# Sorting network: one continuous lagged schedule of the two column groups, with TensorE and ScalarE turns re-sequenced to match

A Trainium2 kernel in raw Bass, reviewed for correctness before it was run.

## The reference

~~~python
import numpy as np
import jax
import jax.numpy as jnp
def _softmax(x, axis=-1):
    return jax.nn.softmax(x, axis=axis)
def _gelu(x):
    return jax.nn.gelu(x, approximate=True)
def _silu(x):
    return jax.nn.silu(x)
def _sigmoid(x):
    return jax.nn.sigmoid(x)
def _layernorm(x, axis=-1, eps=1e-05):
    m = jnp.mean(x, axis=axis, keepdims=True)
    v = jnp.var(x, axis=axis, keepdims=True)
    return (x - m) / jnp.sqrt(v + eps)
def _scatter_add(tgt, idx, src, axis=0):
    return tgt.at[idx].add(src)
def _segment_sum(src, seg, n):
    return jax.ops.segment_sum(src, seg, n)
kernel_name = 'mk_gnn_resnorm_d1_gnn_r8_cb563f'
def setup_inputs(seed: int=0):
    np.random.seed(seed)
    _w = jnp.asarray
    def _rec_inputs():
        import jax
        import jax.numpy as jnp
        _gk = jax.random.key(seed)
        x = -0.0008691 + 1 * jax.random.normal(jax.random.fold_in(_gk, 1), (12500, 128), jnp.float32)
        _s = jax.random.randint(jax.random.fold_in(_gk, 2), (100000,), 0, 12500, jnp.int32)
        _d = jax.random.randint(jax.random.fold_in(_gk, 3), (100000,), 0, 12500, jnp.int32)
        _loop = jnp.arange(12500, dtype=jnp.int32)
        src = jnp.concatenate([_s, _d, _loop])
        dst = jnp.concatenate([_d, _s, _loop])
        _o = jnp.argsort(dst, stable=True)
        src = src[_o]
        dst = dst[_o]
        return (x, src, dst)
    x, src, dst = _rec_inputs()
    def _L0_gnn_setup():
        import jax, jax.numpy as jnp
        import numpy as np
        N_NODES = 1250
        N_EDGES = 80000
        D_IN = 128
        D_OUT = 128
        key = jax.random.key(seed)
        ks = jax.random.split(key, 8)
        x = jax.random.normal(ks[0], (N_NODES, D_IN), dtype=jnp.float32)
        edge_index = jax.random.randint(ks[1], (2, N_EDGES), 0, N_NODES, dtype=jnp.int64)
        batch = jnp.zeros((N_NODES,), dtype=jnp.int64)
        s_in = 1.0 / np.sqrt(D_IN)
        s_out = 1.0 / np.sqrt(D_OUT)
        W_lin = jax.random.uniform(ks[2], (D_OUT, D_IN), jnp.float32, -s_in, s_in)
        b_lin = jax.random.uniform(ks[3], (D_OUT,), jnp.float32, -s_in, s_in)
        W_gate = jax.random.uniform(ks[4], (1, D_IN), jnp.float32, -s_in, s_in)
        b_gate = jax.random.uniform(ks[5], (1,), jnp.float32, -s_in, s_in)
        W_out = jax.random.uniform(ks[6], (D_OUT, D_OUT), jnp.float32, -s_out, s_out)
        b_out = jax.random.uniform(ks[7], (D_OUT,), jnp.float32, -s_out, s_out)
        return {'x': x, 'edge_index': edge_index, 'batch': batch, 'W_lin': W_lin, 'b_lin': b_lin, 'W_gate': W_gate, 'b_gate': b_gate, 'W_out': W_out, 'b_out': b_out}
    _L0_gnn_all = _L0_gnn_setup()
    _L0_gnn_in = {k: v for k, v in _L0_gnn_all.items() if k in ('W_lin', 'b_lin', 'W_gate', 'b_gate', 'W_out', 'b_out')}
    del _L0_gnn_all
    return {'x': x, 'src': src, 'dst': dst, 'L0_gnn_W_lin': _L0_gnn_in['W_lin'], 'L0_gnn_b_lin': _L0_gnn_in['b_lin'], 'L0_gnn_W_gate': _L0_gnn_in['W_gate'], 'L0_gnn_b_gate': _L0_gnn_in['b_gate'], 'L0_gnn_W_out': _L0_gnn_in['W_out'], 'L0_gnn_b_out': _L0_gnn_in['b_out']}
def reference(x, src, dst, L0_gnn_W_lin, L0_gnn_b_lin, L0_gnn_W_gate, L0_gnn_b_gate, L0_gnn_W_out, L0_gnn_b_out):
    import jax
    import jax.numpy as jnp
    def _L0_gnn_ref(x, edge_index, batch, W_lin, b_lin, W_gate, b_gate, W_out, b_out):
        import jax, jax.numpy as jnp
        import numpy as np
        N_NODES = 1250
        N_EDGES = 80000
        D_IN = 128
        D_OUT = 128
        row, col = (edge_index[0], edge_index[1])
        n = x.shape[0]
        messages = x[col]
        gate = messages @ W_gate.T + b_gate
        h = messages @ W_lin.T + b_lin
        g = gate[:, 0]
        seg_max = jax.ops.segment_max(g, row, num_segments=n)
        e = jnp.exp(g - seg_max[row])
        denom = jax.ops.segment_sum(e, row, num_segments=n) + 1e-16
        attn = (e / denom[row])[:, None]
        pooled = jax.ops.segment_sum(attn * h, row, num_segments=n)
        return pooled @ W_out.T + b_out
    edge_index = jnp.stack([src, dst])
    batch0 = jnp.zeros((12500,), jnp.int32)
    x = _layernorm(x + _L0_gnn_ref(x, edge_index, batch0, L0_gnn_W_lin, L0_gnn_b_lin, L0_gnn_W_gate, L0_gnn_b_gate, L0_gnn_W_out, L0_gnn_b_out), axis=-1)
    return x
_drawn_inputs = setup_inputs
def setup_inputs(seed=0):
    import zlib
    import numpy as np
    out = dict(_drawn_inputs(seed))
    spreads = {}
    factors = {}
    for name, (base, spread) in spreads.items():
        noise = np.random.default_rng([zlib.crc32(name.encode()), seed]).standard_normal(out[name].shape)
        drawn = base * np.exp(spread * noise) if base else spread * noise
        out[name] = jnp.asarray(drawn.astype(out[name].dtype))
    for name, factor in factors.items():
        out[name] = (out[name] * factor).astype(out[name].dtype)
    return out
~~~

## The kernel before

This version passed the check below.

Parts that the change does not touch are left out, as marked.

~~~python
import numpy as np
import concourse.bass as bass
from concourse import mybir
from contextlib import ExitStack
F32 = mybir.dt.float32
BF16 = mybir.dt.bfloat16
I32 = mybir.dt.int32
ALU = mybir.AluOpType
ACT = mybir.ActivationFunctionType
AX = mybir.AxisListType
ENGINE = mybir.EngineType
P = 128
NODES, FEAT, EDGES = 12500, 128, 212500
BLOCKS = -(-NODES // P)
LAST_ROWS = NODES - (BLOCKS - 1) * P
DST_BITS, PLACE_BITS = 14, 8
BLOCK_SHIFT = DST_BITS + PLACE_BITS
KEY_BASE = 0x40000000
PAD_PLACE = 255
DST_MASK, PLACE_MASK = (1 << DST_BITS) - 1, (1 << PLACE_BITS) - 1
LAST_KEY = KEY_BASE | (BLOCKS - 1) << BLOCK_SHIFT | PAD_PLACE << DST_BITS
LOG_COLS, LOG_ROWS = 8, 7
BIG = 7
LOG_BIG = LOG_COLS + LOG_ROWS
LOG_KEYS = LOG_BIG + 3
BCOLS = 1 << LOG_COLS
COLS = BIG * BCOLS
KEYS = P * COLS
HALF = COLS // 2
BANK = 512
PARTS = [(0, 4), (4, 7)]
LAG = 2
MAIN_COLS = 1656
REST_ROWS, REST_COLS = 14, 38
PAD_AT = MAIN_COLS + REST_COLS
TAIL_ROWS = 16
LO, HI, HCOLS = 16, 7, 4
EDGE_COLS = 1696
HGROUPS = EDGE_COLS // HCOLS
T = 40
CHUNKS = 44
BATCH = 4
NB = T // BATCH
EARLY = T // 2
WIDTH = FEAT + 1
ROW = FEAT + 2
NODE_ROWS, NODE_COLS = 125, 100
GATE_COLS = 10
NEG = -1.0e30
GB = 7
GROUPS = BLOCKS // GB
# ... lines 52 to 58 left out
def graph_attention(nc, x, src, dst, w_lin, b_lin, w_gate, b_gate, w_out, b_out, out):
    check_shapes()
    with ExitStack() as ctx:
        def sb(name, shape, dt=F32):
            return ctx.enter_context(nc.sbuf_tensor(name, shape, dt))
        def sem(name):
            return ctx.enter_context(nc.semaphore(name))
        table = nc.dram_tensor("node_table", (NODES, ROW), F32).ap()
        skeys = nc.dram_tensor("sorted_keys", (1 + KEYS + TAIL_ROWS * P,), I32).ap()
# ... lines 68 to 130 left out
        def again(buf, k, width):
            return buf[:, k * HALF:k * HALF + GB * width].rearrange("p (c f) -> p c f", f=width)
        x_grp, y_grp, pooled = ([again(buf, k, FEAT) for k in range(2)] for buf in (rows_a, rows_b, turn_a))
        resid = [again(turn_b, k, FEAT) for k in range(2)]
        pooled_t = [arena[:, k * HALF:k * HALF + GB * P].rearrange("p (c f) -> p c f", f=P) for k in range(2)]
        free_at = 2 * T * ROW
# ... lines 137 to 149 left out
        bank = [ctx.enter_context(nc.psum_tensor(f"bank{k}", [P, 512], F32)) for k in range(8)]
# ... lines 151 to 157 left out
        def tile_ps(slot):
            return bank[slot // 2][:, (slot % 2) * 256:(slot % 2) * 256 + WIDTH]
        src_loaded, dst_loaded, x_loaded, weights_loaded = sem("src_loaded"), sem("dst_loaded"), sem("x_loaded"), sem("weights_loaded")
        iotas_ready, consts_ready = sem("iotas_ready"), sem("consts_ready")
# ... lines 162 to 165 left out
        bias_iota_ready, bias_split, bias_spread, bias_copied = sem("bias_iota_ready"), sem("bias_split"), sem("bias_spread"), sem("bias_copied")
        steps_done, turned, turn_copied = ([sem(f"{name}{g}") for g in range(2)] for name in ("steps_done", "turned", "turn_copied"))
        part_stored = [sem(f"part_stored{g}") for g in range(2)]
        blank_ready, sums_blank = sem("blank_ready"), sem("sums_blank")
# ... lines 170 to 172 left out
        rows_gathered = [sem(f"rows_gathered{k}") for k in range(2)]
        gather_buf_free, late_gathered = sem("gather_buf_free"), sem("late_gathered")
        gates_turned, run_max_done, tile_max_turned, carry_done, carry_turned = (
            sem("gates_turned"), sem("run_max_done"), sem("tile_max_turned"), sem("carry_done"), sem("carry_turned"))
        expo_done, expo_turned, weights_ready = sem("expo_done"), sem("expo_turned"), sem("weights_ready")
        spread_done, tiles_summed, sums_added = sem("spread_done"), sem("tiles_summed"), sem("sums_added")
        x_in = [sem(f"x_in{k}") for k in range(2)]
        dens_ready, pooled_ready, pooled_turned, pooled_copied, y_ready, y_used = (
            sem("dens_ready"), sem("pooled_ready"), sem("pooled_turned"), sem("pooled_copied"), sem("y_ready"), sem("y_used"))
        var_ready, std_ready, norm_ready, out_ready = sem("var_ready"), sem("std_ready"), sem("norm_ready"), sem("out_ready")
        normalised = sem("normalised")
        stored = [sem(f"stored{k}") for k in range(2)]
        to_cols, to_rows = {}, {}
        steps = LOG_COLS * (LOG_COLS - 1) // 2
        for k in range(LOG_COLS, LOG_KEYS + 1):
            steps += 1 + max(0, k - LOG_BIG)
            to_cols[k] = steps
            steps += min(k - LOG_COLS, LOG_ROWS)
            to_rows[k] = steps
            steps += LOG_COLS
        all_steps = steps
        turning = range(LOG_COLS + 1, LOG_KEYS + 1)
        def cols_of(g):
            return slice(PARTS[g][0] * BCOLS, PARTS[g][1] * BCOLS)
        def banks_of(k, back, g):
            lo, hi = PARTS[g][0] * BCOLS, PARTS[g][1] * BCOLS
            for n in range(2):
                at = lo + n * BANK
                yield bank[4 * back + 2 * g + n], at, min(BANK, hi - at), 4 * (k - LOG_COLS - 1) + 2 * back + n + 1
        def loop(engine, start, end):
            return nc.Fori(start, end, engines=[engine], hint_back_edge=True)
        block = ctx.enter_context(nc.Block())
        def group_of(a, g, parts):
            if parts == "whole":
                return a[bass.ds(g * GB * P, GB * P), :].rearrange("(c p) f -> p c f", p=P)
            if parts == "full":
                return a[g * GB * P:g * GB * P + (GB - 1) * P, :].rearrange("(c p) f -> p c f", p=P)
            return a[NODES - LAST_ROWS:NODES, :]
        @block.sync
        def _(sp):
            main, rest = slice(0, P * MAIN_COLS), slice(P * MAIN_COLS, EDGES)
            sp.dma_start(src_i[:, 0:MAIN_COLS], src[main].rearrange("(p n) -> p n", n=MAIN_COLS)).then_inc(src_loaded, 16)
            sp.wait_ge(blank_ready, 1)
# ... lines 216 to 225 left out
            def store_keys(g):
                sp.wait_ge(steps_done[g], all_steps)
                lo, hi = PARTS[g]
                sp.dma_start(skeys[1 + lo * P * BCOLS:1 + hi * P * BCOLS].rearrange("(b p c) -> p b c", p=P, c=BCOLS),
                             rows_a.ap().bitcast(I32)[:, cols_of(g)].rearrange("p (b c) -> p b c", c=BCOLS)).then_inc(part_stored[g], 16)
            def load_chunk(i, par):
                for shift in range(3):
# ... lines 233 to 246 left out
            load_chunk(CHUNKS - 1, 1)
            def load_x(g, par, last=False):
                if last:
                    sp.dma_start(x_grp[par][:, 0:GB - 1, :], group_of(x, g, "full")).then_inc(x_in[par], 16)
                    sp.dma_start(x_grp[par][0:LAST_ROWS, GB - 1, :], group_of(x, g, "rest")).then_inc(x_in[par], 16)
                else:
                    sp.dma_start(x_grp[par][:, :, :], group_of(x, g, "whole")).then_inc(x_in[par], 16)
            def store(g, par, last=False):
                sp.wait_ge(out_ready, g + 1)
                if last:
                    sp.dma_start(group_of(out, g, "full"), y_grp[par][:, 0:GB - 1, :]).then_inc(stored[par], 16)
                    sp.dma_start(group_of(out, g, "rest"), y_grp[par][0:LAST_ROWS, GB - 1, :]).then_inc(stored[par], 16)
                else:
                    sp.dma_start(group_of(out, g, "whole"), y_grp[par][:, :, :]).then_inc(stored[par], 16)
            def step(g, par, last=False):
                sp.wait_ge(y_used, g + 3)
                load_x(g + 2, par, last)
                store(g, par)
            load_x(0, 0)
            load_x(1, 1)
            with sp.Fori(0, GROUPS // 2 - 2) as j:
                step(2 * j, 0)
                step(2 * j + 1, 1)
            step(GROUPS - 4, 0)
            step(GROUPS - 3, 1, last=True)
            store(GROUPS - 2, 0)
            store(GROUPS - 1, 1, last=True)
            sp.wait_ge(stored[0], 16 * (GROUPS // 2))
            sp.wait_ge(stored[1], 16 * (GROUPS // 2 + 1))
            sp.wait_ge(table_stored, 16)
        @block.gpsimd
        def _(pool):
# ... lines 279 to 297 left out
            def gather(par, tiles, gathered):
                for t in tiles:
                    pool.indirect_dma_start(out=gathered_rows[par][:, t, :], out_offset=None, in_=table[:, :],
                                            in_offset=bass.IndirectOffsetOnAxis(ap=gather_at[par][:, t:t + 1], axis=0)
                                            ).then_inc(gathered, 16)
            def gather_chunks(j, last=False):
                for c in range(4):
                    par = c % 2
                    pool.wait_ge(prep_copied, 4 * j + (c + 1))
                    pool.wait_ge(gather_buf_free, 4 * j + (c + 1))
                    pool.nop(nofuse=True)
                    early = EARLY if last and c == 3 else T
                    gather(par, range(early), rows_gathered[par])
                    gather(par, range(early, T), late_gathered)
            with loop(ENGINE.Pool, 0, CHUNKS // 4 - 1) as j:
                gather_chunks(j)
            gather_chunks(CHUNKS // 4 - 1, last=True)
            def pool_group(g, par):
                if not (isinstance(g, int) and g < 2):
                    pool.wait_ge(pooled_turned, g - 1)
                here = sums[:, bass.ds(g * GB * WIDTH, GB * WIDTH)].rearrange("p (c w) -> p c w", w=WIDTH)
# ... lines 319 to 328 left out
        def _(act):
            act.dma_start(wg[:, :], w_gate.partition_broadcast(P)).then_inc(weights_loaded, 16)
            act.dma_start(bg[:, :], b_gate.rearrange("(a n) -> a n", a=1).partition_broadcast(P)).then_inc(weights_loaded, 16)
            act.dma_start(wl_sb[:, :], w_lin).then_inc(weights_loaded, 16)
            act.dma_start(wo_sb[:, :], w_out).then_inc(weights_loaded, 16)
            act.dma_start(bl_col[:, :], b_lin.rearrange("(n a) -> n a", a=1)).then_inc(weights_loaded, 16)
            act.dma_start(bias2[1:2, :], b_out.rearrange("(a n) -> a n", a=1)).then_inc(weights_loaded, 16)
            act.wait_ge(wo_turned, 1)
            act.activation(wo_t[:, :], bank[4][:, 0:P], ACT.Copy).then_inc(wo_copied, 1)
            act.wait_ge(wc_ready, 1)
            act.activation(wc_t[:, :], bank[5][:, 0:P], ACT.Copy)
            act.activation(bias2[0:1, :], bank[5][0:1, P:2 * P], ACT.Copy).then_inc(wc_copied, 1)
            act.wait_ge(weights_loaded, 16 * 6)
            for c in range(NODE_COLS // GATE_COLS):
                act.wait_ge(prod_ready, c + 1)
                for n in range(GATE_COLS):
                    at = c * GATE_COLS + n
                    last = act.activation(gate_junk[0:NODE_ROWS], gate_prod[0:NODE_ROWS, n, :], ACT.Copy,
                                          accum_out=gate_sum[0:NODE_ROWS, at:at + 1])
                    act.drain()
                act.drain().then_inc(prod_used, 1)
            act.activation(node_rows[:, :, FEAT + 1], gate_sum[0:NODE_ROWS, :], ACT.Identity,
                           bias=bg[0:NODE_ROWS, 0:1]).then_inc(gates_ready, 1)
            for k in turning:
                for back, into in ((0, turn_a), (1, rows_a)):
                    for g in range(2):
                        for ps, at, n, filled in banks_of(k, back, g):
                            act.wait_ge(turned[g], filled)
                            act.activation(into[:, at:at + n], ps[:, 0:n], ACT.Copy).then_inc(turn_copied[g], 1)
            def copy_prep(i, par):
                act.wait_ge(prep_turned, i + 1)
                act.activation(gather_at[par][:, :], prep_ps[:, 0, :], ACT.Copy)
                act.activation(place_t[par][:, :], prep_ps[:, 1, :], ACT.Copy)
                act.activation(offs[par][:, :], tile_block_ps, ACT.Copy)
                act.activation(tile_pen[par][:, :], tile_pen_ps, ACT.Copy)
                act.drain().then_inc(prep_copied, 1)
            def weigh(i, par, tiles=slice(0, T)):
                act.wait_ge(expo_turned, i + 1)
                act.activation(weights[par][:, :, tiles], expo_ps[:, :, tiles], ACT.Exp).then_inc(weights_ready, 1)
            copy_prep(0, 0)
            act.wait_ge(bias_spread, 1)
            for c, n in ((0, 4), (4, GB - 4)):
                last = act.activation(bias_of[:, c:c + n, :], bank[c // 4][0:6 * GB, 0:n * P].rearrange("p (c f) -> p c f", f=P), ACT.Copy)
            last.then_inc(bias_copied, 1)
            with loop(ENGINE.Activation, 0, CHUNKS // 2 - 1) as j:
                for par in range(2):
                    copy_prep(2 * j + (par + 1), 1 - par)
                    weigh(2 * j + par, par)
            copy_prep(CHUNKS - 1, 1)
            weigh(CHUNKS - 2, 0)
            weigh(CHUNKS - 1, 1, slice(0, EARLY))
            weigh(CHUNKS, 1, slice(EARLY, T))
            def copy_pooled(g, par):
                act.wait_ge(pooled_turned, g + 1)
                for c, n in ((0, 4), (4, GB - 4)):
                    act.activation(pooled_t[par][:, c:c + n, :], bank[2 * par + c // 4][:, 0:n * P].rearrange("p (c f) -> p c f", f=P), ACT.Copy)
                act.activation(share_t[par][:, :], bank[2 * par + 1][0:6 * GB, 3 * P:], ACT.Copy)
                act.drain().then_inc(pooled_copied, 1)
            def take_root(g, par):
                act.wait_ge(var_ready, g + 1)
                act.activation(std[par][:, :], mean_var[par][:, :, 1], ACT.Sqrt, bias=eps_col[:, 0:1]).then_inc(std_ready, 1)
            def normalise(g, par, stores):
# ... lines 391 to 393 left out
                for c in range(GB):
                    last = act.activation(y_grp[par][:, c, :], resid[par][:, c, :], ACT.Identity,
                                          scale=inv_std[par][:, c:c + 1], bias=shift[par][:, c:c + 1])
                    if c in (3, GB - 1):
                        last.then_inc(normalised, 1)
                act.drain().then_inc(out_ready, 1)
            act.activation(std[0][:, 0:1], eps_col[:, :], ACT.Sqrt)
            copy_pooled(0, 0)
            copy_pooled(1, 1)
            def step(g, par, stores, more=True):
                take_root(g, par)
                if more:
                    copy_pooled(g + 2, par)
                normalise(g, par, stores)
            step(0, 0, None)
            step(1, 1, None)
            with loop(ENGINE.Activation, 1, GROUPS // 2 - 1) as j:
                step(2 * j, 0, 16 * j)
                step(2 * j + 1, 1, 16 * j)
            step(GROUPS - 2, 0, 16 * (GROUPS // 2 - 1), more=False)
            step(GROUPS - 1, 1, 16 * (GROUPS // 2 - 1), more=False)
        @block.tensor
        def _(pe):
            pe.wait_ge(weights_loaded, 16 * 6)
            pe.wait_ge(consts_ready, 1)
            pe.nop(nofuse=True)
            pe.transpose(bank[4][:, 0:P], wo_sb[:, :], ident[:, :]).then_inc(wo_turned, 1)
            pe.wait_ge(wo_copied, 1)
            pe.matmul(bank[5][:, 0:P], lhsT=wl_sb[:, :], rhs=wo_t[:, :], start=True, stop=True)
            pe.matmul(bank[5][0:1, P:2 * P], lhsT=bl_col[:, :], rhs=wo_t[:, :], start=True, stop=True).then_inc(wc_ready, 1)
            pe.wait_ge(onehots_ready, 1)
            for g in range(HGROUPS):
                last = pe.matmul(hist_ps, lhsT=onehot[:, g, 0:LO, :].rearrange("p c k -> p (c k)"),
                                 rhs=onehot[:, g, LO:LO + HI, :].rearrange("p c k -> p (c k)"),
                                 start=g == 0, stop=g == HGROUPS - 1)
            last.then_inc(hist_ready, 1)
            pe.wait_ge(spread_ready, 1)
            pe.matmul(count_ps, lhsT=ones[0:LO * HCOLS, :], rhs=hist_spread[:, :, :].rearrange("p h l -> p (h l)"),
                      start=True, stop=True).then_inc(counts_ready, 1)
            for k in turning:
                for back in range(2):
                    if back:
                        from_ = (turn_a, turn_b)[min(k - LOG_COLS, LOG_ROWS) % 2]
                    else:
                        from_ = (rows_a, rows_b)[max(0, k - LOG_BIG) % 2]
                    for g in range(2):
                        pe.wait_ge(steps_done[g], (to_rows if back else to_cols)[k])
                        for ps, at, n, _ in banks_of(k, back, g):
                            for q in range(0, n, P):
                                last = pe.transpose(ps[:, q:q + P], from_[:, at + q:at + q + P], ident[:, :])
                            last.then_inc(turned[g], 1)
            pe.drain().then_inc(gather_buf_free, 2)
            def turn_prep(i):
                pe.wait_ge(prep_done, i + 1)
                if not (isinstance(i, int) and i == 0):
                    pe.wait_ge(prep_copied, i)
                pe.nop(nofuse=True)
                pe.transpose(prep_ps[:, 0, :], dst_f[:, :], ident[0:T, 0:T])
                pe.transpose(prep_ps[:, 1, :], place_f[:, :], ident[0:T, 0:T])
                pe.transpose(tile_block_ps, sums_at[:, :], ident[0:T, 0:T])
            def turn_pen(i, par):
                pe.transpose(tile_pen_ps, pen_tile[par][:, P - 1:P], ident[0:T, 0:T]).then_inc(prep_turned, 1)
            turn_prep(0)
            turn_pen(0, 0)
            pe.wait_ge(bias_split, 1)
            for c in range(GB):
                for k in range(3):
                    last = pe.matmul(bank[c // 4][0:6 * GB, (c % 4) * P:(c % 4 + 1) * P], lhsT=bias_at[:, c, k, :],
                                     rhs=bias_parts[:, k, :], start=k == 0, stop=k == 2)
            last.then_inc(bias_spread, 1)
            pe.wait_ge(bias_copied, 1)
            def turn_softmax(i, par, n=T):
                pe.nop(nofuse=True)
                pe.transpose(gate_rows[0:n], gathered_rows[par][:, 0:n, FEAT + 1], ident[:, :]).then_inc(gates_turned, 1)
                pe.wait_ge(run_max_done, i + 1)
                pe.nop(nofuse=True)
                pe.transpose(tile_max_ps[:, 0:n], run_max[0:n, P - 1:P], ident[0:n, 0:n]).then_inc(tile_max_turned, 1)
                pe.wait_ge(carry_done, i + 1)
                pe.nop(nofuse=True)
                pe.transpose(carry_ps[0:n], carry[0:1, 0:n], ident[0:1, 0:1]).then_inc(carry_turned, 1)
                pe.wait_ge(expo_done, i + 1)
                pe.nop(nofuse=True)
                pe.transpose(expo_ps[:, 0, 0:n], expo[0:n, 0, :], ident[0:n, 0:n])
                pe.transpose(expo_ps[:, 1, 0:n], expo[0:n, 1, :], ident[0:n, 0:n]).then_inc(expo_turned, 1)
            def sum_tiles(i, par, batches):
                for b in batches:
                    pe.wait_ge(spread_done, i * NB + (b + 1))
                    pe.wait_ge(sums_added, i * T + (b + 1) * BATCH)
                    for u in range(BATCH):
                        slot = (b % 2) * BATCH + u
                        last = pe.matmul(tile_ps(slot), lhsT=spread[:, slot, :],
                                         rhs=gathered_rows[par][:, b * BATCH + u, 0:WIDTH], start=True, stop=True)
                    last.then_inc(tiles_summed, 1)
            with loop(ENGINE.PE, 0, CHUNKS // 2 - 1) as j:
                for par in range(2):
# ... lines 489 to 506 left out
            def turn_pooled(g, par):
# ... lines 508 to 510 left out
                for c in range(GB):
                    pe.transpose(bank[2 * par + c // 4][:, (c % 4) * P:(c % 4 + 1) * P], pooled[par][:, c, :], ident[:, :])
                pe.transpose(bank[2 * par + 1][0:6 * GB, 3 * P:], share[:, g * GB:(g + 1) * GB, :].rearrange("p c k -> p (c k)"),
                             ident[:, :]).then_inc(pooled_turned, 1)
            def project(g, par):
                pe.wait_ge(pooled_copied, g + 1)
                pe.wait_ge(y_used, g + 1)
                for c in range(GB):
                    to = bank[4 + 2 * par + c // 4][:, (c % 4) * P:(c % 4 + 1) * P]
                    pe.matmul(to, lhsT=pooled_t[par][:, c, :], rhs=wc_t[:, :], start=True, stop=False)
                    last = pe.matmul(to, lhsT=share_t[par][:, :], rhs=bias_of[:, c, :], start=False, stop=True)
                last.then_inc(y_ready, 1)
            turn_pooled(0, 0)
            turn_pooled(1, 1)
# ... lines 525 to 529 left out
        def _(dve):
# ... lines 531 to 554 left out
            dve.tensor_tensor(flips[:, :], signs[:, 1:], signs[:, 0:LOG_ROWS], ALU.mult)
            e = slice(0, P), slice(0, EDGE_COLS)
            dve.wait_ge(src_loaded, 32)
            dve.tensor_scalar(part_i[e], src_i[e], P - 1, DST_BITS, ALU.bitwise_and, ALU.logical_shift_left)
# ... lines 559 to 562 left out
            dve.wait_ge(dst_loaded, 32)
            keys_i = rows_a.ap().bitcast(I32)
            for here in ((slice(0, P), slice(0, MAIN_COLS)), (slice(0, REST_ROWS), slice(MAIN_COLS, PAD_AT))):
                dve.tensor_tensor(keys_i[here], part_i[here], dst_i[here], ALU.bitwise_or)
            dve.drain()
# ... lines 568 to 578 left out
            dve.drain().then_inc(onehots_ready, 1)
            rows, turns = (rows_a, rows_b), (turn_a, turn_b)
            done = [0, 0]
            def after_last(g):
                if done[g]:
                    dve.wait_ge(steps_done[g], done[g])
            def step_ends(g, ins):
                ins.then_inc(steps_done[g], 1)
                done[g] += 1
            def exchange_both_ways(g, a, b, s, k):
                form = dict(d=2, b=1 << (k - s - 1), t=2, j=1 << s)
                va, vb = (v[:, cols_of(g)].rearrange("p (a d b t j) -> p a d b t j", **form) for v in (a, b))
                after_last(g)
                for d in range(2):
                    lo, hi = va[:, :, d, :, 0, :], va[:, :, d, :, 1, :]
                    dve.tensor_tensor(vb[:, :, d, :, 0, :], lo, hi, ALU.min if d else ALU.max)
                    ins = dve.tensor_tensor(vb[:, :, d, :, 1, :], lo, hi, ALU.max if d else ALU.min)
                step_ends(g, ins)
            def exchange(g, a, b, s):
                va, vb = (v[:, cols_of(g)].rearrange("p (a t j) -> p a t j", t=2, j=1 << s) for v in (a, b))
                after_last(g)
                dve.tensor_tensor(vb[:, :, 0, :], va[:, :, 0, :], va[:, :, 1, :], ALU.min)
                step_ends(g, dve.tensor_tensor(vb[:, :, 1, :], va[:, :, 0, :], va[:, :, 1, :], ALU.max))
            def exchange_big(g, a, b, s):
                va, vb = (v[:, :].rearrange("p (b c) -> p b c", c=BCOLS) for v in (a, b))
                after_last(g)
                blocks = range(*PARTS[g])
                for n in blocks:
                    mate = n + (1 << s)
                    if not n >> s & 1 and mate < BIG:
                        dve.tensor_tensor(vb[:, n, :], va[:, n, :], va[:, mate, :], ALU.min)
                        ins = dve.tensor_tensor(vb[:, mate, :], va[:, n, :], va[:, mate, :], ALU.max)
                    elif not n >> s & 1:
                        ins = dve.tensor_copy(vb[:, n, :], va[:, n, :])
                step_ends(g, ins)
            def sign_of(k, n):
                return 1 if k == LOG_KEYS or n >> (k - LOG_BIG) & 1 else -1
            def set_signs(g, k):
                after_last(g)
                if k < LOG_BIG:
                    c = k - LOG_COLS
                    ins = dve.tensor_scalar(rows_a[:, cols_of(g)], rows_a[:, cols_of(g)], flips[:, c:c + 1], None, ALU.mult)
                elif k == LOG_BIG:
                    for n in range(*PARTS[g]):
                        here = rows_a[:, n * BCOLS:(n + 1) * BCOLS]
                        ins = dve.tensor_scalar(here, here, signs[:, LOG_ROWS:], float(sign_of(k, n)), ALU.mult, ALU.mult)
                else:
                    for n in range(*PARTS[g]):
                        if sign_of(k, n) != sign_of(k - 1, n):
                            here = rows_a[:, n * BCOLS:(n + 1) * BCOLS]
                            ins = dve.tensor_scalar(here, here, -1.0, None, ALU.mult)
                step_ends(g, ins)
            def short_phases(g):
                n = 0
                for k in range(1, LOG_COLS):
                    for s in reversed(range(k)):
                        exchange_both_ways(g, rows[n % 2], rows[1 - n % 2], s, k)
                        n += 1
                assert n % 2 == 0
            def by_turns(steps, step, lag=LAG):
                for n in range(steps + lag):
                    if n < steps:
                        step(0, n)
                    if n >= lag:
                        step(1, n - lag)
            short_phases(0)
            dve.wait_ge(hist_ready, 1)
            q = LO * HCOLS
            dve.tensor_tensor(hist_kept[:, :, :], hist_ps, same_col[:, :].unsqueeze(1).to_broadcast([q, HI, HCOLS]), ALU.mult)
            dve.drain()
            dve.tensor_reduce(hist_sum[:, :], hist_kept[:, :, :], AX.X, ALU.add)
            dve.drain()
            dve.tensor_tensor(hist_spread[:, :, :], hist_sum[:, :].unsqueeze(2).to_broadcast([q, HI, LO]),
                              is_lo[:, :].unsqueeze(1).to_broadcast([q, HI, LO]), ALU.mult).then_inc(spread_ready, 1)
            dve.wait_ge(counts_ready, 1)
            dve.tensor_scalar(padn_i[:, :], count_ps[:, 0:BLOCKS], -1.0, None, ALU.mult)
            dve.drain()
            dve.tensor_scalar(padn_j[:, :], padn_i[:, :], P - 1, None, ALU.bitwise_and)
            dve.drain()
            dve.tensor_scalar(pad_off[:, :], padn_j[:, :], part_idx[:, 0:1], as_float(LAST_KEY), ALU.is_le, ALU.mult)
            dve.drain()
            dve.tensor_tensor(rows_a[:, PAD_AT:PAD_AT + BLOCKS], padkey_i.ap().bitcast(F32), pad_off[:, :], ALU.max)
            dve.drain()
            short_phases(1)
            for k in range(LOG_COLS, LOG_KEYS + 1):
                if k == LOG_KEYS:
                    set_signs(0, k)
                    for g in range(2):
                        after_last(g)
                    for n in range(BIG - 4):
                        a0, a1, b0, b1 = (v[:, m * BCOLS:(m + 1) * BCOLS] for v in (rows_a, rows_b) for m in (n, n + 4))
                        dve.tensor_tensor(b0, a0, a1, ALU.min)
                        dve.tensor_tensor(b1, a0, a1, ALU.max)
                    alone = slice((BIG - 4) * BCOLS, 4 * BCOLS)
                    step_ends(0, dve.tensor_copy(rows_b[:, alone], rows_a[:, alone]))
                    dve.drain().then_inc(steps_done[1], 2)
                    done[1] += 2
                    big_from = 1
                else:
                    for g in range(2):
                        set_signs(g, k)
                    big_from = 0
                big = list(reversed(range(max(0, k - LOG_BIG))))
                for n in range(big_from, len(big)):
                    for g in range(2):
                        exchange_big(g, rows[n % 2], rows[1 - n % 2], big[n])
                def step_in_turned(g, n):
                    if n == 0:
                        dve.wait_ge(turn_copied[g], 4 * (k - LOG_COLS - 1) + 2)
                    exchange(g, turns[n % 2], turns[1 - n % 2], min(k - LOG_COLS, LOG_ROWS) - 1 - n)
                def step_in_rows(g, n):
                    if n == 0 and k > LOG_COLS:
                        dve.wait_ge(turn_copied[g], 4 * (k - LOG_COLS - 1) + 4)
                    exchange(g, rows[n % 2], rows[1 - n % 2], LOG_COLS - 1 - n)
                by_turns(min(k - LOG_COLS, LOG_ROWS), step_in_turned)
                by_turns(LOG_COLS, step_in_rows, LOG_COLS if k == LOG_KEYS else LAG)
            assert done == [all_steps, all_steps]
            dve.wait_ge(sums_blank, 1)
            dve.drain().then_inc(sums_added, 2 * BATCH)
            def prepare(i, j_uses, par):
                dve.wait_ge(k3_loaded[par], j_uses * 48 + 48)
                own = k3[par][:, 1, :]
                dve.tensor_scalar(node_i[:, :, :], k3[par][:, :, :], DST_BITS, None, ALU.logical_shift_right)
                dve.tensor_scalar(dst_r[:, :], own, DST_MASK, None, ALU.bitwise_and)
                dve.tensor_scalar(place_r[:, :], own, DST_BITS, PLACE_MASK, ALU.logical_shift_right, ALU.bitwise_and)
                dve.tensor_scalar(prev_place_i[:, :], k3[par][:, 0, 0:1], DST_BITS, PLACE_MASK, ALU.logical_shift_right, ALU.bitwise_and)
                dve.tensor_scalar(block_i[:, :], k3[par][:, 1, 0:1], BLOCK_SHIFT, 127, ALU.logical_shift_right, ALU.bitwise_and)
                dve.drain().then_inc(k3_used, 1)
                if not (isinstance(i, int) and i == 0):
                    dve.wait_ge(prep_turned, i)
                dve.tensor_copy(node_f[:, :, :], node_i[:, :, :])
                dve.tensor_copy(dst_f[:, :], dst_r[:, :])
                dve.tensor_copy(place_f[:, :], place_r[:, :])
                dve.tensor_copy(prev_place[par][:, :], prev_place_i[:, :])
                dve.tensor_scalar(sums_at[:, :], block_i[:, :], float(WIDTH), None, ALU.mult)
                dve.drain()
                dve.tensor_scalar(pen_tile[par][:, :], node_f[:, 1, :], node_f[:, 0, 0:1], NEG, ALU.not_equal, ALU.mult)
# ... lines 716 to 720 left out
            def softmax(i, par, n=T):
                dve.wait_ge(gates_turned, i + 1)
                dve.tensor_tensor_scan(run_max[0:n, :], pen[par][0:n, 0, :], gate_rows[0:n], NEG, ALU.add, ALU.max)
                dve.drain().then_inc(run_max_done, 1)
                dve.wait_ge(tile_max_turned, i + 1)
                dve.tensor_tensor_scan(carry[0:1, 1:n + 1], tile_pen[par][:, 0:n], tile_max_ps[:, 0:n], carry[0:1, 0:1], ALU.add, ALU.max)
                dve.drain().then_inc(carry_done, 1)
                dve.wait_ge(carry_turned, i + 1)
# ... lines 729 to 731 left out
                dve.drain()
                dve.scalar_tensor_tensor(run_max2[0:n, :], pen_tile[par][0:n, :], carry_col[0:n, 0:1], run_max[0:n, :], ALU.add, ALU.max)
                dve.drain()
                dve.tensor_tensor_scan(seg_max[0:n, ::-1], pen[par][0:n, 1, ::-1], run_max2[0:n, ::-1], NEG, ALU.add, ALU.max)
                dve.drain()
                dve.tensor_tensor(expo[0:n, 0, :], gate_rows[0:n], seg_max[0:n, :], ALU.subtract)
# ... lines 738 to 741 left out
            def spread_tile(par, t, slot):
                return dve.tensor_scalar(spread[:, slot, :], iota_row[:, :], place_t[par][:, t:t + 1],
                                         weights[par][:, 0, t:t + 1], ALU.is_equal, ALU.mult)
            def add_tile(i, par, t, slot, at_col):
# ... lines 746 to 763 left out
            def add_tiles(i, softmaxes, par, batches):
# ... lines 765 to 769 left out
                for b in range(first, end + 2):
                    if b < end and (b - first) % 2 == 0:
                        n = min(2, end - b) * BATCH
                        got = nc.values_load_multi_w_load_instructions(
                            offs[par][0:1, b * BATCH:b * BATCH + n], engines=[mybir.EngineType.DVE], min_val=0,
# ... lines 775 to 828 left out
            def scale_and_shift(g, par):
# ... lines 830 to 833 left out
                dve.drain().then_inc(norm_ready, 1)
            def step(g, par, x_count, peeled=None):
                add_x(g, par, x_count, peeled)
                if not (isinstance(g, int) and g == 0):
# ... lines 838 to 847 left out
_INS = ['x', 'src', 'dst', 'L0_gnn_W_lin', 'L0_gnn_b_lin', 'L0_gnn_W_gate', 'L0_gnn_b_gate', 'L0_gnn_W_out', 'L0_gnn_b_out']
def kernel(**inputs):
# ... lines 850 to 853 left out
    for name in _INS:
        a = np.ascontiguousarray(inputs[name])
        arrays[f"in_{name}"] = a
        args.append(nc.dram_tensor(f"in_{name}", a.shape, mybir.dt.from_np(a.dtype), kind="ExternalInput").ap())
    out = nc.dram_tensor("out_0", (NODES, FEAT), F32, kind="ExternalOutput").ap()
# ... lines 859 to 862 left out
~~~

## The change

The sort runs on two independent column groups. Previously both groups met at each phase boundary, and the lag applied only inside the turned and row exchanges. The change lists all steps of phases 8 to 17 (signs, block exchanges, turned exchanges, row exchanges) and lets group 1 follow group 0 by two steps throughout, so that transposes of one group hide behind exchanges of the other. TensorE and ScalarE walk a shared list of turns sorted by step number plus the lag, and only the cross-group exchange of phase 18 still joins the groups.

~~~diff
--- before.py
+++ after.py
@@ -190,9 +190,10 @@
             steps += min(k - LOG_COLS, LOG_ROWS)
             to_rows[k] = steps
             steps += LOG_COLS
         all_steps = steps
-        turning = range(LOG_COLS + 1, LOG_KEYS + 1)
+        turning = [(k, back, g, at[k]) for k in range(LOG_COLS + 1, LOG_KEYS + 1) for back, at in enumerate((to_cols, to_rows)) for g in range(2)]
+        turning.sort(key=lambda turn: turn[3] + LAG * turn[2])
         def cols_of(g):
             return slice(PARTS[g][0] * BCOLS, PARTS[g][1] * BCOLS)
         def banks_of(k, back, g):
             lo, hi = PARTS[g][0] * BCOLS, PARTS[g][1] * BCOLS
@@ -348,14 +349,13 @@
                     act.drain()
                 act.drain().then_inc(prod_used, 1)
             act.activation(node_rows[:, :, FEAT + 1], gate_sum[0:NODE_ROWS, :], ACT.Identity,
                            bias=bg[0:NODE_ROWS, 0:1]).then_inc(gates_ready, 1)
-            for k in turning:
-                for back, into in ((0, turn_a), (1, rows_a)):
-                    for g in range(2):
-                        for ps, at, n, filled in banks_of(k, back, g):
-                            act.wait_ge(turned[g], filled)
-                            act.activation(into[:, at:at + n], ps[:, 0:n], ACT.Copy).then_inc(turn_copied[g], 1)
+            for k, back, g, _ in turning:
+                into = rows_a if back else turn_a
+                for ps, at, n, filled in banks_of(k, back, g):
+                    act.wait_ge(turned[g], filled)
+                    act.activation(into[:, at:at + n], ps[:, 0:n], ACT.Copy).then_inc(turn_copied[g], 1)
             def copy_prep(i, par):
                 act.wait_ge(prep_turned, i + 1)
                 act.activation(gather_at[par][:, :], prep_ps[:, 0, :], ACT.Copy)
                 act.activation(place_t[par][:, :], prep_ps[:, 1, :], ACT.Copy)
@@ -429,20 +429,18 @@
             last.then_inc(hist_ready, 1)
             pe.wait_ge(spread_ready, 1)
             pe.matmul(count_ps, lhsT=ones[0:LO * HCOLS, :], rhs=hist_spread[:, :, :].rearrange("p h l -> p (h l)"),
                       start=True, stop=True).then_inc(counts_ready, 1)
-            for k in turning:
-                for back in range(2):
-                    if back:
-                        from_ = (turn_a, turn_b)[min(k - LOG_COLS, LOG_ROWS) % 2]
-                    else:
-                        from_ = (rows_a, rows_b)[max(0, k - LOG_BIG) % 2]
-                    for g in range(2):
-                        pe.wait_ge(steps_done[g], (to_rows if back else to_cols)[k])
-                        for ps, at, n, _ in banks_of(k, back, g):
-                            for q in range(0, n, P):
-                                last = pe.transpose(ps[:, q:q + P], from_[:, at + q:at + q + P], ident[:, :])
-                            last.then_inc(turned[g], 1)
+            for k, back, g, steps in turning:
+                if back:
+                    from_ = (turn_a, turn_b)[min(k - LOG_COLS, LOG_ROWS) % 2]
+                else:
+                    from_ = (rows_a, rows_b)[max(0, k - LOG_BIG) % 2]
+                pe.wait_ge(steps_done[g], steps)
+                for ps, at, n, _ in banks_of(k, back, g):
+                    for q in range(0, n, P):
+                        last = pe.transpose(ps[:, q:q + P], from_[:, at + q:at + q + P], ident[:, :])
+                    last.then_inc(turned[g], 1)
             pe.drain().then_inc(gather_buf_free, 2)
             def turn_prep(i):
                 pe.wait_ge(prep_done, i + 1)
                 if not (isinstance(i, int) and i == 0):
@@ -634,14 +632,27 @@
                     for s in reversed(range(k)):
                         exchange_both_ways(g, rows[n % 2], rows[1 - n % 2], s, k)
                         n += 1
                 assert n % 2 == 0
-            def by_turns(steps, step, lag=LAG):
-                for n in range(steps + lag):
-                    if n < steps:
-                        step(0, n)
+            def sort_step(g, k, kind, n):
+                if kind == "signs":
+                    set_signs(g, k)
+                elif kind == "big":
+                    exchange_big(g, rows[n % 2], rows[1 - n % 2], k - LOG_BIG - 1 - n)
+                elif kind == "turned":
+                    if n == 0:
+                        dve.wait_ge(turn_copied[g], 4 * (k - LOG_COLS - 1) + 2)
+                    exchange(g, turns[n % 2], turns[1 - n % 2], min(k - LOG_COLS, LOG_ROWS) - 1 - n)
+                else:
+                    if n == 0 and k > LOG_COLS:
+                        dve.wait_ge(turn_copied[g], 4 * (k - LOG_COLS - 1) + 4)
+                    exchange(g, rows[n % 2], rows[1 - n % 2], LOG_COLS - 1 - n)
+            def by_turns(steps, lag):
+                for n in range(len(steps) + lag):
+                    if n < len(steps):
+                        sort_step(0, *steps[n])
                     if n >= lag:
-                        step(1, n - lag)
+                        sort_step(1, *steps[n - lag])
             short_phases(0)
             dve.wait_ge(hist_ready, 1)
             q = LO * HCOLS
             dve.tensor_tensor(hist_kept[:, :, :], hist_ps, same_col[:, :].unsqueeze(1).to_broadcast([q, HI, HCOLS]), ALU.mult)
@@ -659,40 +670,28 @@
             dve.drain()
             dve.tensor_tensor(rows_a[:, PAD_AT:PAD_AT + BLOCKS], padkey_i.ap().bitcast(F32), pad_off[:, :], ALU.max)
             dve.drain()
             short_phases(1)
-            for k in range(LOG_COLS, LOG_KEYS + 1):
-                if k == LOG_KEYS:
-                    set_signs(0, k)
-                    for g in range(2):
-                        after_last(g)
-                    for n in range(BIG - 4):
-                        a0, a1, b0, b1 = (v[:, m * BCOLS:(m + 1) * BCOLS] for v in (rows_a, rows_b) for m in (n, n + 4))
-                        dve.tensor_tensor(b0, a0, a1, ALU.min)
-                        dve.tensor_tensor(b1, a0, a1, ALU.max)
-                    alone = slice((BIG - 4) * BCOLS, 4 * BCOLS)
-                    step_ends(0, dve.tensor_copy(rows_b[:, alone], rows_a[:, alone]))
-                    dve.drain().then_inc(steps_done[1], 2)
-                    done[1] += 2
-                    big_from = 1
-                else:
-                    for g in range(2):
-                        set_signs(g, k)
-                    big_from = 0
-                big = list(reversed(range(max(0, k - LOG_BIG))))
-                for n in range(big_from, len(big)):
-                    for g in range(2):
-                        exchange_big(g, rows[n % 2], rows[1 - n % 2], big[n])
-                def step_in_turned(g, n):
-                    if n == 0:
-                        dve.wait_ge(turn_copied[g], 4 * (k - LOG_COLS - 1) + 2)
-                    exchange(g, turns[n % 2], turns[1 - n % 2], min(k - LOG_COLS, LOG_ROWS) - 1 - n)
-                def step_in_rows(g, n):
-                    if n == 0 and k > LOG_COLS:
-                        dve.wait_ge(turn_copied[g], 4 * (k - LOG_COLS - 1) + 4)
-                    exchange(g, rows[n % 2], rows[1 - n % 2], LOG_COLS - 1 - n)
-                by_turns(min(k - LOG_COLS, LOG_ROWS), step_in_turned)
-                by_turns(LOG_COLS, step_in_rows, LOG_COLS if k == LOG_KEYS else LAG)
+            def kinds(k, lengths):
+                return [(k, kind, n) for kind, length in lengths for n in range(length)]
+            order = []
+            for k in range(LOG_COLS, LOG_KEYS):
+                order += kinds(k, (("signs", 1), ("big", max(0, k - LOG_BIG)), ("turned", min(k - LOG_COLS, LOG_ROWS)), ("rows", LOG_COLS)))
+            by_turns(order, LAG)
+            set_signs(0, LOG_KEYS)
+            for g in range(2):
+                after_last(g)
+            for n in range(BIG - 4):
+                a0, a1, b0, b1 = (v[:, m * BCOLS:(m + 1) * BCOLS] for v in (rows_a, rows_b) for m in (n, n + 4))
+                dve.tensor_tensor(b0, a0, a1, ALU.min)
+                dve.tensor_tensor(b1, a0, a1, ALU.max)
+            alone = slice((BIG - 4) * BCOLS, 4 * BCOLS)
+            step_ends(0, dve.tensor_copy(rows_b[:, alone], rows_a[:, alone]))
+            dve.drain().then_inc(steps_done[1], 2)
+            done[1] += 2
+            big = kinds(LOG_KEYS, (("big", LOG_KEYS - LOG_BIG),))[1:]
+            by_turns(big + kinds(LOG_KEYS, (("turned", LOG_ROWS),)), LAG)
+            by_turns(kinds(LOG_KEYS, (("rows", LOG_COLS),)), LOG_COLS)
             assert done == [all_steps, all_steps]
             dve.wait_ge(sums_blank, 1)
             dve.drain().then_inc(sums_added, 2 * BATCH)
             def prepare(i, j_uses, par):
~~~

## The check

The check is the build for the chip, then a run in the instruction-level simulator with its race detector on. The run must end, and the outputs must be finite and agree with the reference within bounds. The ways it can end:

A. it passes
B. a data race: two accesses to the same memory (SBUF, PSUM or DRAM) that nothing orders, a PSUM bank conflict among them
C. a semaphore race: a wait that different increments can meet, or an increment or clear that is not ordered with a wait and can change what the wait sees
D. deadlock or hang: instructions wait on each other for ever, whether the build finds the cycle, the simulator stops, or the run times out
E. NaN or inf turns up in an output or on the way
F. wrong values: finite, but they differ from the reference by more than the check allows
G. a read of memory that was never written or still holds another tile's data, or an access out of bounds
H. the build refuses the kernel: no space, an operand or instruction that the hardware rules do not allow, or a check of the builder such as low-precision accumulation
I. the chip stops the program with an error

## The review, before the run

**Deadlock from the new order (largest risk).** VectorE, TensorE and ScalarE are all in order, so `turning` must agree with `by_turns`. The step totals are:

| k | `to_cols` | `to_rows` |
|---|---|---|
| 9 | 38 | 39 |
| 10 | 48 | 50 |
| 11 | 59 | 62 |
| 15 | 113 | 120 |
| 16 | 130 | 137 |
| 17 | 148 | 155 |
| 18 | 167 | 174 |

The total is 182.

- In the main `by_turns(order, LAG)`, slot m runs group 0's step m and then group 1's step m-2. A turn with key K = steps + 2g is therefore available by the end of slot K-29 and first needed in slot K-28. Every turn with key at most K is available by then, so sorting by K cannot block.
- Phase 9 is the sharp case. It has one turned step, and the keys are 38 (g0, back 0), 39 (g0, back 1), 40 (g1, back 0), 41 (g1, back 1). The old nesting would have TensorE wait for `steps_done[1]` to reach 38 while VectorE, with group 1 at 37, waits for `turn_copied[0]` to reach 4. The sort removes that cycle.
- Phase 10 has a tie at 50: (g1, back 0) and (g0, back 1). The stable sort puts g1 first. Slot 21 brings group 0 to 50 and group 1 to 48 before slot 22 blocks, so either order works.
- In phase 18 the keys are 167, 169, 174, 176. `by_turns(big + ..., LAG)` produces them in that order, and the rows with lag 8 start only after all four turns can be fed.
- ScalarE walks the same list, so it cannot disagree with TensorE.

**Counts.** `order` holds 9+10+...+18 = 135 steps, and 28+135 = 163. Phase 18 gives group 0 1+1+2+7+8 and group 1 2+2+7+8, which is 19 each, so both reach 182 and the assert on `done` holds. Within a group the sorted turns stay monotonic. The thresholds `4 * (k - LOG_COLS - 1) + 2` and `+ 4` therefore still mean that both banks of that turn were copied. Each semaphore has one incrementing engine.

**Cross-group data.**
- Phases 16 and 17 use shifts 0 and (1, 0). Group 0 pairs blocks (0,1),(2,3) and (0,2),(1,3). Group 1 pairs (4,5) with 6 copied, and (4,6) with 5 copied. None leaves its part.
- Shift 2 occurs only in phase 18, after `after_last(g)` for both groups. The closing `dve.drain().then_inc(steps_done[1], 2)` orders group 1's next step after the shared writes.
- `[1:]` keeps `n` at 1 and 2, giving shifts 1 and 0 and ending in `rows_b`. TensorE reads that, since 18-15 is odd.

**SBUF reuse.** ScalarE writes `into[:, at:at + n]` only in the group's own columns, while VectorE's next step on that group is the one that waits on `turn_copied[g]`. TensorE finishes reading `from_` before `turned[g]`, which precedes that copy. A step of the other group running at the same time uses columns 0–1023 or 1024–1791 and never overlaps. Same-engine dependencies keep `after_last(g)` before each step.

**PSUM.** `bank[4 * back + 2 * g + n]` gives eight different banks to the four kinds of turn. A bank is refilled only after ScalarE's copy, through `turn_copied[g]`, VectorE and `steps_done[g]`. Banks 4 and 5 also held the transposed `wo_sb` and the weight products. The first back turn of group 0 needs `steps_done[0]` at 39, which needs ScalarE copies issued after those reads. VectorE reads the histogram and count results before any step that releases a turn.

**Python scope.** `steps` is local to the tensor body, and `at` in the comprehension does not leak. `sort_step` takes `k` as an argument. `kinds` yields `(k, kind, n)`, which matches `sort_step(0, *steps[n])`.

**Values.** Each group executes the same operations in the same order as before, so the sorted keys are identical. No shape, dtype or operand changes.

**After the sort.** The last turn is still (18, back, g1), so the drain into `gather_buf_free` and the waits on `all_steps` keep their meaning.

The place deserving least trust is the hand-matched pair of `turning.sort` and `by_turns`. It closes for every phase above.

A 93%, B 2%, C 1%, D 2%, E 0.3%, F 0.7%, G 0.3%, H 0.5%, I 0.2%

Forecast: A

## The result

The version passed the check.

## An earlier try

An earlier version of this change deadlocked:

~~~text
DeadlockException: Deadlock detected!
simulate(): machine quiescent with 52 timeline(s) still parked — deadlock:
  core 0 I-1524: parked on SemWait { wait: SyncWait { sync_type: semaphore, id: 128, ant_name: Some("turned1"), wait_mode: sem_ge_imm, wait_value: Some(1), wait_reg: None }, receive_overhead_ns: 8 }
  core 0 I-1526: parked on DeviceAcquire { device: Engine { engine: Activation, component: WAIT_STAGE }, role: OTHER, parts: DeviceParts { mask: 65535, mode: 0 } }
  core 0 I-1528: parked on DeviceAcquire { device: Engine { engine: Activation, component: WAIT_STAGE }, role: OTHER, parts: DeviceParts { mask: 65535, mode: 0 } }
  core 0 I-1530: parked on DeviceAcquire { device: Engine { engine: Activation, component: WAIT_STAGE }, role: OTHER, parts: DeviceParts { mask: 65535, mode: 0 } }
  core 0 I-1532: parked on DeviceAcquire { device: Engine { engine: Activation, component: WAIT_STAGE }, role: OTHER, parts: DeviceParts { mask: 65535, mode: 0 } }
  core 0 I-1534: parked on DeviceAcquire { device: Engine { engine: Activation, component: WAIT_STAGE }, role: OTHER, parts: DeviceParts { mask: 65535, mode: 0 } }
[cut]
~~~

From that version to this one:

~~~diff
--- before.py
+++ after.py
@@ -185,19 +185,20 @@
         to_cols, to_rows = {}, {}
         steps = LOG_COLS * (LOG_COLS - 1) // 2
         for k in range(LOG_COLS, LOG_KEYS + 1):
             steps += 1 + max(0, k - LOG_BIG)
             to_cols[k] = steps
             steps += min(k - LOG_COLS, LOG_ROWS)
             to_rows[k] = steps
             steps += LOG_COLS
         all_steps = steps
-        turning = range(LOG_COLS + 1, LOG_KEYS + 1)
+        turning = [(k, back, g, at[k]) for k in range(LOG_COLS + 1, LOG_KEYS + 1) for back, at in enumerate((to_cols, to_rows)) for g in range(2)]
+        turning.sort(key=lambda turn: turn[3] + LAG * turn[2])
         def cols_of(g):
             return slice(PARTS[g][0] * BCOLS, PARTS[g][1] * BCOLS)
         def banks_of(k, back, g):
             lo, hi = PARTS[g][0] * BCOLS, PARTS[g][1] * BCOLS
             for n in range(2):
                 at = lo + n * BANK
                 yield bank[4 * back + 2 * g + n], at, min(BANK, hi - at), 4 * (k - LOG_COLS - 1) + 2 * back + n + 1
         def loop(engine, start, end):
             return nc.Fori(start, end, engines=[engine], hint_back_edge=True)
@@ -343,24 +344,23 @@
                 act.wait_ge(prod_ready, c + 1)
                 for n in range(GATE_COLS):
                     at = c * GATE_COLS + n
                     last = act.activation(gate_junk[0:NODE_ROWS], gate_prod[0:NODE_ROWS, n, :], ACT.Copy,
                                           accum_out=gate_sum[0:NODE_ROWS, at:at + 1])
                     act.drain()
                 act.drain().then_inc(prod_used, 1)
             act.activation(node_rows[:, :, FEAT + 1], gate_sum[0:NODE_ROWS, :], ACT.Identity,
                            bias=bg[0:NODE_ROWS, 0:1]).then_inc(gates_ready, 1)
-            for k in turning:
-                for back, into in ((0, turn_a), (1, rows_a)):
-                    for g in range(2):
-                        for ps, at, n, filled in banks_of(k, back, g):
-                            act.wait_ge(turned[g], filled)
-                            act.activation(into[:, at:at + n], ps[:, 0:n], ACT.Copy).then_inc(turn_copied[g], 1)
+            for k, back, g, _ in turning:
+                into = rows_a if back else turn_a
+                for ps, at, n, filled in banks_of(k, back, g):
+                    act.wait_ge(turned[g], filled)
+                    act.activation(into[:, at:at + n], ps[:, 0:n], ACT.Copy).then_inc(turn_copied[g], 1)
             def copy_prep(i, par):
                 act.wait_ge(prep_turned, i + 1)
                 act.activation(gather_at[par][:, :], prep_ps[:, 0, :], ACT.Copy)
                 act.activation(place_t[par][:, :], prep_ps[:, 1, :], ACT.Copy)
                 act.activation(offs[par][:, :], tile_block_ps, ACT.Copy)
                 act.activation(tile_pen[par][:, :], tile_pen_ps, ACT.Copy)
                 act.drain().then_inc(prep_copied, 1)
             def weigh(i, par, tiles=slice(0, T)):
                 act.wait_ge(expo_turned, i + 1)
@@ -424,30 +424,28 @@
             pe.wait_ge(onehots_ready, 1)
             for g in range(HGROUPS):
                 last = pe.matmul(hist_ps, lhsT=onehot[:, g, 0:LO, :].rearrange("p c k -> p (c k)"),
                                  rhs=onehot[:, g, LO:LO + HI, :].rearrange("p c k -> p (c k)"),
                                  start=g == 0, stop=g == HGROUPS - 1)
             last.then_inc(hist_ready, 1)
             pe.wait_ge(spread_ready, 1)
             pe.matmul(count_ps, lhsT=ones[0:LO * HCOLS, :], rhs=hist_spread[:, :, :].rearrange("p h l -> p (h l)"),
                       start=True, stop=True).then_inc(counts_ready, 1)
-            for k in turning:
-                for back in range(2):
-                    if back:
-                        from_ = (turn_a, turn_b)[min(k - LOG_COLS, LOG_ROWS) % 2]
-                    else:
-                        from_ = (rows_a, rows_b)[max(0, k - LOG_BIG) % 2]
-                    for g in range(2):
-                        pe.wait_ge(steps_done[g], (to_rows if back else to_cols)[k])
-                        for ps, at, n, _ in banks_of(k, back, g):
-                            for q in range(0, n, P):
-                                last = pe.transpose(ps[:, q:q + P], from_[:, at + q:at + q + P], ident[:, :])
-                            last.then_inc(turned[g], 1)
+            for k, back, g, steps in turning:
+                if back:
+                    from_ = (turn_a, turn_b)[min(k - LOG_COLS, LOG_ROWS) % 2]
+                else:
+                    from_ = (rows_a, rows_b)[max(0, k - LOG_BIG) % 2]
+                pe.wait_ge(steps_done[g], steps)
+                for ps, at, n, _ in banks_of(k, back, g):
+                    for q in range(0, n, P):
+                        last = pe.transpose(ps[:, q:q + P], from_[:, at + q:at + q + P], ident[:, :])
+                    last.then_inc(turned[g], 1)
             pe.drain().then_inc(gather_buf_free, 2)
             def turn_prep(i):
                 pe.wait_ge(prep_done, i + 1)
                 if not (isinstance(i, int) and i == 0):
                     pe.wait_ge(prep_copied, i)
                 pe.nop(nofuse=True)
                 pe.transpose(prep_ps[:, 0, :], dst_f[:, :], ident[0:T, 0:T])
                 pe.transpose(prep_ps[:, 1, :], place_f[:, :], ident[0:T, 0:T])
                 pe.transpose(tile_block_ps, sums_at[:, :], ident[0:T, 0:T])
~~~

## Why

**The turn order against VectorE's schedule.** The earlier try decides this. It already had the new `by_turns` on VectorE, but TensorE and ScalarE still walked the turns nested by k, `back`, `g`. It deadlocked, with one ScalarE instruction parked on `turned1` at wait_value 1. For g = 1 the value 1 comes from `4 * (k - LOG_COLS - 1) + 2 * back + n + 1` only at k = 9, back = 0, n = 0.

The code order at that point gives the cycle. `order` starts from 28 finished steps. Its entries 9, 10 and 11 are (9, signs), (9, turned 0) and (9, rows 0).
- VectorE, trip 11 of the main `by_turns`: `sort_step(0, *steps[n])` comes first. It is rows 0 of phase 9 and waits for `turn_copied[0]` to reach 4. Behind it in the same trip stands group 1's signs step, which would raise `steps_done[1]` from 37 to 38.
- TensorE, nested order: turn (9, 0, g1) waits for `steps_done[1]` at 38. Behind it stands (9, 1, g0).
- ScalarE, nested order: the copy of (9, 0, g1) waits for `turned[1]` at 1. Behind it stands the copy of (9, 1, g0), which VectorE needs.

Each engine waits on something that stands behind another engine's wait. The printed text shows only ScalarE's wait; the other two follow from the code.

**What the sort changes.** The keys `turn[3] + LAG * turn[2]` in nested order are 38, 40, 39, 41 for phase 9, 48, 50, 50, 52 for phase 10, 59, 61, 62, 64 for phase 11, and 167, 169, 174, 176 for phase 18. Only phase 9 is out of order, because its single turned step is shorter than the lag of 2. Phase 10 has two turned steps and ties, and either order works there. The sort therefore swaps exactly one pair, (9, 0, g1) with (9, 1, g0). A turn with key K is released in trip K − 29 of the main `by_turns` and first needed in trip K − 28, so in the main list no turn that VectorE waits for stands behind one still to be released.

**Small slips, not run.** A key of `turn[3]` alone gives 38, 38, 39, 39 and restores the cycle. Sorting TensorE's list and leaving ScalarE's nested also blocks: ScalarE would wait for `turned[1]` before copying (9, 1, g0).

**Counts.** Within one group the steps rise strictly, so the sort keeps each group's turns in order. The thresholds `+ 2` and `+ 4` in `sort_step` still name the same copies. `order` holds 135 steps per group and phase 18 adds 19. 28 + 135 + 19 = 182 agrees with `assert done == [all_steps, all_steps]`.

**Data between the groups.** Until phase 18 every block exchange stays within blocks 0–3 or 4–6, so a lag across phase boundaries reads nothing of the other group. The shift-2 exchange stands after `after_last(g)` for both groups, and `dve.drain().then_inc(steps_done[1], 2)` orders group 1 after it. `[1:]` keeps n at 1 and 2, which ends in `rows_b`, where TensorE reads. Starting at 0 would fail while the kernel is built: for group 1 at shift 2 neither branch of `exchange_big` is taken, so `ins` is unassigned at `step_ends(g, ins)` (not run).

**PSUM.** `bank[4 * back + 2 * g + n]` keeps the four kinds of turn in different banks. A refill waits for `steps_done[g]`, which lies behind VectorE's wait on `turn_copied[g]`.

**Not settled.** No timing is shown, so the gain from the longer overlap is unknown. The passing run also has no variant with another `LAG`.

## On a chip

The wait order rests on the code's lists and counts, not on timing, so the absence of the cycle should carry over. The Trainium skill, "PSUM — Partial Sum Buffer", says two engines on one bank and quadrant at the same time raise an error and can get wrong data; the bank formula and semaphores in the code keep the turns apart, but no chip run is shown, nor any speed.

## The review in hindsight

The forecast was right, and for the right reason. The deciding step is: "The old nesting would have TensorE wait for `steps_done[1]` to reach 38 while VectorE, with group 1 at 37, waits for `turn_copied[0]` to reach 4. The sort removes that cycle." The earlier try deadlocked at that phase: the parked ScalarE wait on `turned1` at 1 is the copy of (9, 0, g1), the turn in the review's cycle.

The general argument, available by the end of trip K − 29 and needed in trip K − 28, covers the remaining phases of the main list, and phase 18 was checked separately because it has its own `by_turns` calls. The tie at 50 was worked out rather than assumed. The review could have added that the sort differs from the nesting in only one pair. No real flaw shows.

## What to carry to other kernels

When one in-order engine's schedule is staggered, every in-order engine that feeds it and waits on it must issue its work in an order that fits the staggered one. Compare the two lists by position, as well as the totals of the semaphores. Look first at the shortest phase: here a phase with one turned step under a lag of two was the only place where the nested order differed from the sorted one, and the earlier try deadlocked there. A shared list keeps TensorE and ScalarE in agreement with each other; that its sort key, lag included, matches VectorE's schedule still has to be checked phase by phase.
